# A change to a kernel

A Trainium2 kernel in raw Bass. Each change is traced through the code before it is run; then its result is given, and at the end why.

## The inputs

From the reference program:

~~~python
kernel_name = 'mk_perceiver_d1_seqx_r4_3489e7'
~~~

The reference program's inputs, by name, type and shape:

~~~text
x: float32 [32, 32, 512]
ctx_512: float32 [32, 257, 128]
L0_xattn_Wq: float32 [2048, 512]
L0_xattn_w_kc_q: float32 [16, 128, 384]
L0_xattn_w_kc_kv: float32 [16, 128, 128]
L0_xattn_W_qr: float32 [16, 384, 64]
L0_xattn_W_kr: float32 [16, 128, 64]
L0_xattn_Wo: float32 [512, 2048]
L0_attn_ln_w: float32 [512]
L0_attn_ln_b: float32 [512]
L0_attn_W_in: float32 [512, 2576]
L0_attn_dt_bias: float32 [16]
L0_attn_A_log: float32 [16]
L0_attn_D: float32 [16]
L0_attn_norm_w: float32 [1024]
L0_attn_W_out: float32 [1024, 512]
L0_attn_fc1_w: float32 [512, 2048]
L0_attn_fc1_b: float32 [2048]
L0_attn_fc2_w: float32 [2048, 512]
L0_attn_fc2_b: float32 [512]
L0_ffn_gate_weight: float32 [8, 512]
L0_ffn_gate_w: float32 [8, 352, 512]
L0_ffn_up_w: float32 [8, 352, 512]
L0_ffn_down_w: float32 [8, 512, 352]
L0_ffn_sh_gate_w: float32 [704, 512]
L0_ffn_sh_up_w: float32 [704, 512]
L0_ffn_sh_down_w: float32 [512, 704]
~~~

## The kernel

This version passes the check below. Parts that the changes do not touch are left out, as marked.

~~~python
from contextlib import ExitStack
import concourse.bass as bass
from concourse import mybir
F32 = mybir.dt.float32
F32R = mybir.dt.float32r
U32 = mybir.dt.uint32
ALU = mybir.AluOpType
ACT = mybir.ActivationFunctionType
AX_X = mybir.AxisListType.X
P = 128
B, S, D = 32, 32, 512
L = 257
# ... lines 13 to 15 left out
HALF = 512
NHALF = TOK // HALF
BPT = P // S
H, K, CQ, R = 16, 128, 384, 64
# ... lines 20 to 22 left out
def wait(e, sem, value):
    if isinstance(value, int) and value <= 0:
        return
    e.wait_ge(sem, value)
# ... lines 27 to 30 left out
class Names:
    def __init__(self, nc, ctx, tag, side=None):
        self.nc, self.ctx, self.tag, self.side = nc, ctx, tag, side
    def sb(self, name, shape, dt=F32):
        return self.ctx.enter_context(self.nc.sbuf_tensor(f"{self.tag}_{name}", shape, dt, side=self.side))
    def sem(self, name):
        made = self.nc.alloc_semaphore(f"{self.tag}_{name}")
        SEMAPHORES.append(made)
        return made
# ... lines 40 to 47 left out
class Norm:
# ... lines 49 to 79 left out
    def rows(self, v, t):
        v.wait_ge(self.rstd_done, 1 + t // (TT // 2))
        v.tensor_scalar(self.xn[:, t, :], self.g["x"][:, ORDER[t], :], self.mv[:, t, 0:1], self.rstd[:, t, 0:1],
                        ALU.subtract, ALU.mult).then_inc(self.normed, 1)
    def low_part(self, v, t):
        toks = slice(t * P, (t + 1) * P)
        v.wait_ge(self.hi_done, t + 1)
        v.tensor_tensor(self.g["xT_lo"][:, :, toks], self.bank(t), self.g["xT_hi"][:, :, toks].bitcast(F32),
                        ALU.subtract).then_inc(self.lo_done, 1)
# ... lines 89 to 109 left out
    def high_part(self, act, t):
        act.wait_ge(self.transposed, t + 1)
        act.activation(self.g["xT_hi"][:, :, t * P:(t + 1) * P], self.bank(t), ACT.Copy).then_inc(self.hi_done, 1)
class AffineNorm:
# ... lines 114 to 132 left out
    def rows(self, v, i, r):
# ... lines 134 to 138 left out
        v.tensor_scalar(out, self.g["x"][:, t, :], self.mv[:, t, 0:1], self.rstd[:, t, r:r + 1],
                        ALU.subtract, ALU.mult).then_inc(done, 1)
# ... lines 141 to 157 left out
    def high_part(self, act, i):
        act.wait_ge(self.scaled_ok, DC * (i + 1))
        act.activation(self.columns("xT_hi", i), self.scaled, ACT.Copy).then_inc(self.hi_done, 1)
    def low_part(self, e, i):
        e.wait_ge(self.hi_done, i + 1)
        e.tensor_tensor(self.columns("xT_lo", i), self.scaled, self.columns("xT_hi", i).bitcast(F32), ALU.subtract).then_inc(self.lo_done, 1)
class TileNorm(Norm):
# ... lines 165 to 175 left out
    def rows(self, v, t):
        v.wait_ge(self.rstd_done, t + 1)
        v.tensor_scalar(self.xn[:, t, :], self.g["x"][:, t, :], self.mv[:, t, 0:1], self.rstd[:, t, 0:1],
                        ALU.subtract, ALU.mult).then_inc(self.normed, 1)
# ... lines 180 to 187 left out
    def high_part(self, act, t):
        act.wait_ge(self.transposed, t + 1)
        act.activation(self.columns("xT_hi", t), self.bank(t), ACT.Copy).then_inc(self.hi_done, 1)
    def low_part(self, v, t):
        v.wait_ge(self.hi_done, t + 1)
# ... lines 193 to 198 stand in the diff
def place_of(b):
    return (b + B // 2) % B
def attention_operands(g):
    halves = [g["xT_hi"][:, c, :] for c in range(DC)] + [g["xT_lo"][:, c, :] for c in range(2)]
# ... lines 203 to 205 left out
def heads_programs(nc, d, g, q, G_hi, G_lo, rows, cols):
    psum, x, xT_hi, xT_lo, ident = g["psum"], g["x"], g["xT_hi"], g["xT_lo"], g["ident"]
    NB, AB, XB, RB, KT, GB = 0, 1, 2, 4, 6, 7
    NP = H // 2
    BPP = B // NP
    with ExitStack() as ctx:
        n = Names(nc, ctx, "heads")
        norm = Norm(n, g, q[:, TT:2 * TT, :], loaded=g["x_loaded"], banks=(5, 6))
        wq = n.sb("wq", [P, 2, D])
        kcqT = n.sb("kcqT", [P, 2, QC, P])
        wkr = n.sb("wkr", [2 * R, P])
        kckv = n.sb("kckv", [P, 2, P])
        woT = n.sb("woT", [P, 2, D])
        last = q[:, 2 * TT:, (H - 2) * S:]
# ... lines 220 to 224 left out
        sinb, turn = (a[:].rearrange("p (c k) -> p c k", k=P) for a in (cols, rows))
        cosb = x[:, 3, 2 * P:4 * P].rearrange("p (c k) -> p c k", k=P)
        row, cosr, sinr, t2 = (raw[0:B, i, j, :] for i in range(2) for j in range(2))
        turned = rows[0:B, 0:P]
# ... lines 229 to 241 left out
        g_ready, g_hi_kept, g_kept = (n.sem(k) for k in ("g_ready", "g_hi_kept", "g_kept"))
# ... lines 243 to 246 left out
        kvT_ready, kvT_ok = n.sem("kvT_ready"), n.sem("kvT_ok")
        kv_out = [n.sem(f"kv_out{u}") for u in range(KVB)]
        first_lo, first_q_hi, first_q = n.sem("first_lo"), n.sem("first_q_hi"), n.sem("first_q")
        g["kv_out"] = kv_out
        loaded, rotated, turned_T, kept = n.sem("loaded"), n.sem("rotated"), n.sem("turned_T"), n.sem("kept")
        def gpsimd(pool):
# ... lines 253 to 256 left out
            for b in range(B):
# ... lines 258 to 274 left out
                pool.tensor_tensor(kvr, kvr, tailb[:, b // 2 % 2, b % 2:b % 2 + 1, :].to_broadcast([P, 2, P]),
                                   ALU.subtract).then_inc(rot, 1)
        def sync(sp):
# ... lines 278 to 287 left out
            def load_g(p):
                wait(sp, g_ready, 2 * p)
                sp.dma_start(kckv[:], d["kckv"][2 * p:2 * p + 2].rearrange("u p k -> p u k")).then_inc(g_in, 16)
                sp.dma_start(woT[:], d["woT"][2 * p * P:(2 * p + 2) * P, :].rearrange("(u k) j -> k u j", u=2)).then_inc(g_in, 16)
# ... lines 292 to 323 left out
            load_g(0)
# ... lines 325 to 328 left out
            for p in range(NP):
                contexts(BPP * p)
                if p + 2 < NP:
                    load_n(p + 2)
                contexts(BPP * p + 1)
                contexts(BPP * p + 2)
# ... lines 335 to 342 stand in the diff
                wait(pe, n_kept, p)
                for u in range(2):
                    for c in range(QC):
                        m = pe.matmul(psum[:, NB, u * R:(u + 1) * R], kcqT[:, u, c, :], wqr[:, u, c, :], start=(c == 0), stop=(c == QC - 1))
# ... lines 347 to 356 left out
            def fold_g(h):
                pe.wait_ge(g_in, 32 * (h // 2 + 1))
                wait(pe, g_kept, h)
                pe.matmul(psum[:, GB, :], kckv[:, h % 2, :], woT[:, h % 2, :], start=True, stop=True).then_inc(g_ready, 1)
            def features(p, half):
# ... lines 362 to 365 left out
                cols = slice(half * HALF, (half + 1) * HALF)
                for c in range(DC):
                    m = passes(pe, psum[:, RB + half, :], A_hi[:, c, :], A_lo[:, c, :], xT_hi[:, c, cols], xT_lo[:, c, cols],
                               c == 0, c == DC - 1)
                m.then_inc(r_ready, 1)
            def queries(p, half):
# ... lines 372 to 375 left out
                for i, (k, r) in enumerate(((k_hi, r_hi), (k_hi, r_lo), (k_lo, r_hi))):
                    for u in range(2):
                        own = slice(u * R, (u + 1) * R)
                        m = pe.matmul(psum[:, XB + u, :], k[own, p % 2, :], r[own, half, :], start=(i == 0), stop=(i == 2))
                m.then_inc(q_ready, 1)
            def turn_context(b):
# ... lines 382 to 384 left out
                wait(pe, kvT_ok, b)
                wait(pe, first_lo, min(b - (B - KEPT), 2))
# ... lines 387 to 410 left out
            fold_g(0)
            for p in range(NP):
                if p > 0:
                    features(p, 0)
                    if p + 1 < NP:
                        fold_n(p + 1)
                if p + 1 < NP:
                    turn_context(BPP * p)
                features(p, 1)
                if p + 1 == NP:
                    turn_context(BPP * p)
                turn_context(BPP * p + 1)
                if p + 1 < NP:
# ... lines 424 to 433 stand in the diff
                act.wait_ge(a_ready, p + 1)
                act.activation(A_hi[:], psum[:, AB, :].rearrange("p (c k) -> p c k", c=DC), ACT.Copy).then_inc(a_hi_kept, 1)
                act.wait_ge(a_in, 32 * (p + 1))
                act.activation(k_hi[:, p % 2, :], wkr[:], ACT.Copy).then_inc(k_hi_kept, 1)
            def keep_features(p, half):
                act.wait_ge(r_ready, 2 * p + half + 1)
                act.activation(r_hi[:, half, :], psum[:, RB + half, :], ACT.Copy).then_inc(r_hi_kept, 1)
            def keep_g(h):
                act.wait_ge(g_ready, h + 1)
                act.activation(G_hi[:, h * D:(h + 1) * D], psum[:, GB, :], ACT.Copy).then_inc(g_hi_kept, 1)
            def context_columns(b):
                act.wait_ge(kvT_ready, b + 1)
                act.activation(kvx[:, b % KVB, 1, :, :], psum[:, KT, 0:2 * P].rearrange("p (c k) -> p c k", k=P),
                               ACT.Copy).then_inc(kvT_ok, 1)
            def store_context(b):
                u = b % KVB
                act.wait_ge(kvT_ok, b + 1)
                act.dma_start(d["kv_all"][b], kvx[:, u, :, :, :].rearrange("p a c k -> p (a c k)")).then_inc(kv_out[u], 16)
            def first_columns(s):
                act.wait_ge(kvT_ready, turn_of(s) + 1)
                act.activation(kvT[:, s, 0, :], psum[:, KT, 0:2 * P], ACT.Copy).then_inc(kvT_ok, 1)
            def first_queries(s):
                act.wait_ge(q_kept[0], H)
                act.wait_ge(q_kept[1], H)
                act.activation(q_hi[:, s, :], q[:, place_of(s), :], ACT.Copy).then_inc(first_q_hi, 1)
            def keep_queries(p, half):
                act.wait_ge(q_ready, 2 * p + half + 1)
                act.activation(queries_of(2 * p, half), psum[:, XB, :].rearrange("p (g b s) -> p g b s", g=2, s=S), ACT.Copy).then_inc(q_kept[0], 1)
# ... lines 462 to 470 left out
            keep_g(0)
            for p in range(NP):
                if p > 0:
                    keep_features(p, 0)
                if p + 1 < NP:
# ... lines 476 to 478 left out
                if p + 1 < NP:
                    context_columns(BPP * p + 1)
                    store_context(BPP * p + 1)
                    keep_a(p + 1)
                else:
                    first_columns(0)
# ... lines 485 to 500 stand in the diff
        def vector(v):
            def keep_n(p):
                v.wait_ge(n_ready, p + 1)
                wait(v, a_ready, p)
                v.tensor_copy(N[:], psum[:, NB, 0:2 * R].rearrange("p (u r) -> p u r", u=2)).then_inc(n_kept, 1)
            def split_a(p):
                v.wait_ge(a_hi_kept, p + 1)
                v.tensor_tensor(A_lo[:], psum[:, AB, :].rearrange("p (c k) -> p c k", c=DC), A_hi[:].bitcast(F32),
                                ALU.subtract).then_inc(a_kept, 1)
                v.wait_ge(k_hi_kept, p + 1)
                v.tensor_tensor(k_lo[:, p % 2, :], wkr[:], k_hi[:, p % 2, :].bitcast(F32), ALU.subtract).then_inc(k_kept, 1)
            def split_features(p, half):
                v.wait_ge(r_hi_kept, 2 * p + half + 1)
                v.tensor_tensor(r_lo[:, half, :], psum[:, RB + half, :], r_hi[:, half, :].bitcast(F32), ALU.subtract).then_inc(r_kept, 1)
            def split_g(h):
                v.wait_ge(g_hi_kept, h + 1)
                own = slice(h * D, (h + 1) * D)
                v.tensor_tensor(G_lo[:, own], psum[:, GB, :], G_hi[:, own].bitcast(F32), ALU.subtract).then_inc(g_kept, 1)
# ... lines 519 to 521 left out
            def first_columns(s):
                v.wait_ge(kvT_ok, turn_of(s) + 1)
                v.tensor_tensor(kvT[:, s, 1, :], psum[:, KT, 0:2 * P], kvT[:, s, 0, :].bitcast(F32), ALU.subtract).then_inc(first_lo, 1)
            def first_queries(s):
                v.wait_ge(first_q_hi, s + 1)
                v.tensor_tensor(q_lo[:, s, :], q[:, place_of(s), :], q_hi[:, s, :].bitcast(F32), ALU.subtract).then_inc(first_q, 1)
# ... lines 528 to 538 left out
            for t in range(TT // 2):
                norm.rows(v, t)
# ... lines 541 to 549 left out
            for t in range(TT // 2, norm.LATE):
                norm.rows(v, t)
# ... lines 552 to 555 left out
            split_g(0)
            for p in range(NP):
                if p > 0:
                    split_features(p, 0)
                    if p + 1 < NP:
                        keep_n(p + 1)
                split_features(p, 1)
                if p + 1 < NP:
                    split_a(p + 1)
                else:
                    first_columns(0)
# ... lines 567 to 583 stand in the diff
    NJ = HS // P
    OH = H // BPT
    with ExitStack() as ctx:
        n = Names(nc, ctx, "att")
# ... lines 588 to 591 left out
        norm = AffineNorm(n, {**g, "xT_hi": xT2_hi, "xT_lo": xT2_lo}, 0, once, twice, scaled.rearrange("p (c k) -> p c k", k=P))
        kept = x[:, TT - KEPT:TT, :].rearrange("p u (a k) -> p u a k", a=2)
        low, total, last, scale = (n.sb(k, [P, 2, NJ]) for k in ("low", "total", "last", "scale"))
        cT_hi = n.sb("cT_hi", [P, 2, H, P], F32R)
        cT_lo = [n.sb("cT_lo", [P, H, P], F32R)[:], g["xT_lo"][:, 2:4, :].rearrange("p c (h k) -> p (c h) k", k=P)]
        S_ = n.sem
        rows_in, cols_in = S_("rows_in"), S_("cols_in")
        kv_hi_ok, kv_ok, kvT_hi_ok, kvT_ok = (S_(x) for x in ("kv_hi_ok", "kv_ok", "kvT_hi_ok", "kvT_ok"))
        q_hi_ok, q_ok = S_("q_hi_ok"), S_("q_ok")
        sc_ready, low_ok, exp_ok, last_ok, sum_ok, inv_ok, pr_ok = (S_(x) for x in (
            "sc_ready", "low_ok", "exp_ok", "last_ok", "sum_ok", "inv_ok", "pr_ok"))
        pt_ready, pt_hi_ok, pt_ok = (S_(x) for x in ("pt_ready", "pt_hi_ok", "pt_ok"))
        c_ready, c_hi_ok, c_ok, o_ready, o_ok = (S_(x) for x in ("c_ready", "c_hi_ok", "c_ok", "o_ready", "o_ok"))
        pr_far_ok = S_("pr_far_ok")
        stats_ok, wb_in, power_set = S_("stats_ok"), S_("wb_in"), S_("power_set")
        up_in, up_hi_ok, up_ok = S_("up_in"), S_("up_hi_ok"), S_("up_ok")
# ... lines 608 to 613 stand in the diff
        def scale_bank(s):
            return SC + 2 * ((s + 1) % 2)
        def rows_of(s):
            return kept[:, s, 0, :] if s < KEPT else rows[:]
        def columns_of(s):
            return kept[:, s, 1, :] if s < KEPT else cols[:]
        def scores_of(b, i):
            return psum[:, SC + 2 * (b % 2) + i, :].rearrange("p (j k) -> p j k", k=LM)
# ... lines 622 to 627 stand in the diff
                sp.wait_ge(kv_out[b % KVB], 16 * (b // KVB + 1))
                if s > KEPT:
                    sp.wait_ge(kvT_ok, s - DONE)
                sp.dma_start(cols[:], d["kv_all"][b, :, LM:2 * LM]).then_inc(cols_in, 16)
            def load_rows(s):
                if s > KEPT:
                    sp.wait_ge(kv_ok, s)
                sp.dma_start(rows[:], d["kv_all"][turn_of(s), :, 0:LM]).then_inc(rows_in, 16)
# ... lines 636 to 643 left out
            sp.wait_ge(kvT_ok, KEPT - DONE)
# ... lines 645 to 651 left out
            sp.dma_start(up.raw1[:], d["fc1"][0]).then_inc(up_in, 16)
        def gpsimd(pool):
            def rows_lo(b):
                p = b % 2
                pool.wait_ge(kv_hi_ok, b + 1)
                pool.tensor_tensor(kv[:, p, 1, :], rows_of(b), kv[:, p, 0, :].bitcast(F32), ALU.subtract).then_inc(kv_ok, 1)
            def columns_lo(b):
                p = b % 2
                pool.wait_ge(kvT_hi_ok, b + 1 - DONE)
                pool.tensor_tensor(kvT[:, p, 1, :], columns_of(b), kvT[:, p, 0, :].bitcast(F32), ALU.subtract).then_inc(kvT_ok, 1)
            def queries_lo(b):
                p = b % 2
                pool.wait_ge(q_hi_ok, b + 1 - DONE)
                pool.tensor_tensor(q_lo[:, p, :], q[:, place_of(b), :], q_hi[:, p, :].bitcast(F32), ALU.subtract).then_inc(q_ok, 1)
# ... lines 666 to 669 left out
            pool.wait_ge(heads.rot, B)
# ... lines 671 to 685 left out
        def tensor(pe):
            def scores(b):
                p = b % 2
                if b < DONE:
                    pe.wait_ge(heads.first_q, b + 1)
                    pe.wait_ge(heads.first_lo, b + 1)
                else:
                    pe.wait_ge(q_ok, b + 1 - DONE)
                    pe.wait_ge(kvT_ok, b + 1 - DONE)
                if b - 2 in EARLY:
                    pe.wait_ge(norm.scaled_ok, DC * (EARLY.index(b - 2) + 1))
                for i in range(2):
                    wait(pe, exp_ok, NJ * (b - 2) + 2 * i + 2)
                    for j in (2 * i, 2 * i + 1):
                        rows = slice(j * P, (j + 1) * P)
# ... lines 701 to 706 stand in the diff
                    pe.wait_ge((pr_ok, pr_far_ok)[i], b + 1)
                    for j in (2 * i, 2 * i + 1):
                        for c in range(2):
                            m = pe.transpose(psum[:, PT + c, j * P:(j + 1) * P], pr(b)[:, j, c * P:(c + 1) * P], ident[:])
                m.then_inc(pt_ready, 1)
            def context(b):
                p = b % 2
# ... lines 714 to 719 stand in the diff
                               c == 0, c == 1)
                m.then_inc(c_ready, 1)
# ... lines 722 to 728 stand in the diff
                    m = passes(pe, psum[:, OB, :], cT_hi[:, t % 2, h, :], cT_lo[t % 2][:, h, :], G_hi[:, h * D:(h + 1) * D],
                               G_lo[:, h * D:(h + 1) * D], h == 0, h == H - 1)
                if heads_now[-1] == H - 1:
                    m.then_inc(o_ready, 1)
            for s in range(B + 2 + BPT):
                t, k = divmod(s - BPT - 2, BPT)
                these = [OH * k + i for i in range(OH)]
                if s - 1 in EARLY:
                    pe.wait_ge(exp_ok, NJ * min(s, B))
# ... lines 738 to 743 stand in the diff
                    output(t, these[:OH // 2])
                if 0 <= s - 1 < B:
                    transpose_probs(s - 1)
                if t >= 0:
                    output(t, these[OH // 2:])
        def scalar(act):
            def queries_hi(b):
                wait(act, sc_ready, 2 * (b - 1))
                act.activation(q_hi[:, b % 2, :], q[:, place_of(b), :], ACT.Copy).then_inc(q_hi_ok, 1)
            def rows_hi(b):
                wait(act, rows_in, 16 * (b + 1 - KEPT))
                wait(act, c_ready, b - 1)
                act.activation(kv[:, b % 2, 0, :], rows_of(b), ACT.Copy).then_inc(kv_hi_ok, 1)
            def columns_hi(b):
                wait(act, cols_in, 16 * (b + 1 - KEPT))
                wait(act, sc_ready, 2 * (b - 1))
                act.activation(kvT[:, b % 2, 0, :], columns_of(b), ACT.Copy).then_inc(kvT_hi_ok, 1)
# ... lines 761 to 768 left out
            def probs_hi(b):
                act.wait_ge(pt_ready, b + 1)
                wait(act, c_ready, b)
                for c in range(2):
                    act.activation(pT_hi[:, c, :], psum[:, PT + c, :], ACT.Copy).then_inc(pt_hi_ok, 1)
            def context_hi(b):
                t, u = divmod(b, BPT)
                act.wait_ge(c_ready, b + 1)
# ... lines 777 to 784 stand in the diff
                        act.wait_ge(q_ok, 20 + 1 - DONE)
                    norm.scale(act, EARLY.index(s - 1), scale_bank(s))
                if s < B:
                    exponentials(s, 0)
                if 0 <= s - 2 < B:
# ... lines 790 to 802 left out
            act.activation(up.w1_hi[:, 0, :, :], up.raw1[:], ACT.Copy).then_inc(up_hi_ok, 1)
        def vector(v):
# ... lines 805 to 819 left out
            def probs_lo(b):
                for c in range(2):
                    v.wait_ge(pt_hi_ok, 2 * b + c + 1)
                    v.tensor_tensor(pT_lo[:, c, :], psum[:, PT + c, :], pT_hi[:, c, :].bitcast(F32),
                                    ALU.subtract).then_inc(pt_ok, 1)
            def context_lo(b):
                t, u = divmod(b, BPT)
                cols = slice(u * S, (u + 1) * S)
                v.wait_ge(c_hi_ok, b + 1)
                v.scalar_tensor_tensor(cT_lo[t % 2][:, :, cols], psum[:, CT, :].rearrange("p (h s) -> p h s", s=S), tailT[:, b:b + 1],
                                       cT_hi[:, t % 2, :, cols].bitcast(F32), ALU.add, ALU.subtract).then_inc(c_ok, 1)
            def keep_output(t):
                v.wait_ge(o_ready, t + 1)
                v.wait_ge(g["x_back"], 16 * (TT - 2))
# ... lines 834 to 845 stand in the diff
                    norm.rows(v, EARLY.index(s), 0)
                if s < B:
                    normalise(s, 0)
                if s in EARLY:
                    norm.rows(v, EARLY.index(s), 1)
# ... lines 851 to 856 left out
                if s == B + 2 + BPT - 1:
                    v.wait_ge(up_hi_ok, 1)
                    v.tensor_tensor(up.w1_lo[:, 0, :, :], up.raw1[:], up.w1_hi[:, 0, :, :].bitcast(F32), ALU.subtract).then_inc(up_ok, 1)
# ... lines 860 to 867 left out
def phase_opening(nc, heads, attention):
    with nc.Block() as block:
        @block.gpsimd
        def _(pool):
            heads.gpsimd(pool)
            attention.gpsimd(pool)
        @block.sync
        def _(sp):
            heads.sync(sp)
            attention.sync(sp)
        @block.tensor
        def _(pe):
            heads.tensor(pe)
            attention.tensor(pe)
        @block.scalar
        def _(act):
            heads.scalar(act)
            attention.scalar(act)
        @block.vector
        def _(v):
            heads.vector(v)
            attention.vector(v)
DI, HD, NST, NH, NX = 1024, 64, 64, 16, 4
# ... lines 891 to 906 left out
def scores(pe, g, front, t):
    feat, bank = front.feat, {0: 4, 1: 6}.get(t, 0)
    for m in range(2):
        for b in range(BPT):
            cols = slice(t * P + b * S, t * P + (b + 1) * S)
            for r in range(2):
                rows = slice(64 * r, 64 * (r + 1))
                i = pe.matmul(g["psum"][b * S:(b + 1) * S, bank + r, m * P:(m + 1) * P], feat[rows, B0 + m, cols],
                              feat[rows, C0 + REP * m:C0 + REP * (m + 1), cols], start=True, stop=True)
# ... lines 916 to 920 left out
    v.tensor_tensor(w, g["psum"][:, bank:bank + 2, 0:HALF // 2].rearrange("p r (m q) -> p m r q", m=2), w,
                    ALU.mult).then_inc(front.w_ok, 1)
# ... lines 923 to 925 left out
def project_programs(nc, n, d, g, mlp, feat, xt, bias, cumd, front):
    psum, xT_hi, xT_lo, ident = g["psum"], g["xT_hi"], g["xT_lo"], g["ident"]
# ... lines 928 to 950 left out
    def zero_slots(sp, part, parts):
        if part == 0:
            sp.wait_ge(zero_set, 1)
        for c in range(part, NT, parts):
            rows = d["slot_rows"][c * SLOTS:(c + 1) * SLOTS, :].rearrange("(a p) k -> p a k", p=P)
            sp.dma_start(rows, zeros.rearrange("p (o k) -> p o k", o=1).to_broadcast([P, SLOTS // P, D])).then_inc(zeroed, 16)
# ... lines 957 to 1001 left out
    def tensor(pe):
        def chunk(k, p):
            pe.wait_ge(w_ok, k + 1)
            for half in range(NHALF):
                bank = 2 * p + half
                wait(pe, f_kept, 2 * (k - 2) + half + 1)
                cols = slice(half * HALF, (half + 1) * HALF)
# ... lines 1009 to 1043 left out
    def split_hi(act, k, p):
        act.wait_ge(loaded[p], 16 * (k // 2 + 1))
        wait(act, f_ready, 2 * (k - 1))
        act.activation(w_hi[:, :, slot[p]], raw[:, :, slot[p]], ACT.Copy).then_inc(w_hi_ok, 1)
    def scalar_first(act):
# ... lines 1049 to 1052 left out
        act.activation(wx_hi[:], wx[:], ACT.Copy).then_inc(wx_hi_ok, 1)
    def scalar(act):
        def keep(k, p):
            for half in range(NHALF):
                act.wait_ge(f_ready, 2 * k + half + 1)
                act.activation(feat[:, k, half * HALF:(half + 1) * HALF], psum[:, 2 * p + half, :],
                               ACT.Silu if k >= Z0 else ACT.Copy).then_inc(f_kept, 1)
        for k in range(FEATS):
# ... lines 1061 to 1072 left out
            if k == 5:
                act.wait_ge(cumT_ready, 1)
                act.activation(cumT, psum[0:NH, TR:TR + NHALF, :], ACT.Copy).then_inc(cumT_ok, 1)
            if k - 5 in range(ZC):
# ... lines 1077 to 1081 left out
                act.activation(wo_hi[:, c, :], wo_raw, ACT.Copy, scale=nw[:, c:c + 1]).then_inc(wo_hi_ok, 1)
# ... lines 1083 to 1086 left out
    def split(v, k, p):
        v.wait_ge(w_hi_ok, k + 1)
        v.tensor_tensor(w_lo[:, :, slot[p]], raw[:, :, slot[p]], w_hi[:, :, slot[p]].bitcast(F32),
                        ALU.subtract).then_inc(w_ok, 1)
    def vector_first(v):
# ... lines 1092 to 1094 left out
        v.tensor_tensor(wx_lo[:], wx[:], wx_hi[:].bitcast(F32), ALU.subtract).then_inc(wx_ok, 1)
    def vector(v):
# ... lines 1097 to 1125 left out
        def keep_cum():
# ... lines 1127 to 1130 left out
            v.tensor_tensor(bias[:], lndt[:], sums, ALU.subtract).then_inc(cum_ok, 1)
        for t in range(TT):
            keep_dt(t)
        for k in range(2, FEATS):
# ... lines 1135 to 1139 left out
            if k - 7 in range(ZC):
                c = k - 7
                v.wait_ge(wo_hi_ok, c + 1)
                v.scalar_tensor_tensor(out=wo_lo[:, c, :], in0=wo_raw, scalar=nw[:, c:c + 1], in1=wo_hi[:, c, :].bitcast(F32),
                                       op0=ALU.mult, op1=ALU.subtract).then_inc(wo_ok, 1)
# ... lines 1145 to 1158 left out
def scan_programs(nc, ctx, far, d, g, feat, xt, front):
    psum, x = g["psum"], g["x"]
    SB, YB, OB = 0, 2, 6
# ... lines 1162 to 1206 left out
    def scalar(act):
        for t in range(TT):
            act.wait_ge(y_ok, t + 1)
            wait(act, o_ready, t - 1)
            act.activation(y_hi[:, t % 2, :, :], y[:], ACT.Copy).then_inc(yhi_ok, 1)
# ... lines 1212 to 1228 left out
    def vector(v):
# ... lines 1230 to 1236 left out
        def gated_lo(t):
            v.wait_ge(yhi_ok, t + 1)
            v.tensor_tensor(y_lo[:, t % 2, :, :], y[:], y_hi[:, t % 2, :, :].bitcast(F32), ALU.subtract).then_inc(ylo_ok, 1)
# ... lines 1240 to 1255 left out
    def tensor(pe):
# ... lines 1257 to 1260 left out
        def outputs(t):
# ... lines 1262 to 1264 left out
            for m in range(2):
                for r in range(2):
                    k = 2 * m + r
                    for b in range(BPT):
                        rows = slice(b * S, (b + 1) * S)
# ... lines 1270 to 1306 left out
def phase_mlp(nc, d, g, front, up, norm_rows, make_after):
    psum, x, xT_hi, xT_lo = g["psum"], g["x"], g["xT_hi"], g["xT_lo"]
    F, groups = MC * P, MG
    UP, DN = 0, 4
    with ExitStack() as ctx:
# ... lines 1312 to 1319 left out
        S_ = n.sem
# ... lines 1321 to 1332 left out
        after = make_after(n, own)
# ... lines 1334 to 1369 left out
        def _(act):
            def split(k, p):
                wait(act, dn_ready, TT * (k - 1))
                if not is_first(k):
                    act.wait_ge(in1, 16 * k)
                    act.activation(w1_hi[:, p, :, :], raw1[:], ACT.Copy).then_inc(w_hi_ok, 1)
                act.wait_ge(in2, 16 * (k + 1))
                act.activation(w2_hi[:, p, :, :], raw2[:], ACT.Copy).then_inc(w_hi_ok, 1)
            def half_step(k, p, half):
                for c in range(MC):
# ... lines 1380 to 1388 left out
                    act.activation(h_hi[:, c, half * HALF:(half + 1) * HALF], s1[:, m % 2, :], ACT.Copy).then_inc(hhi_ok, 1)
# ... lines 1390 to 1402 left out
        def _(v):
            def split(k, p):
# ... lines 1405 to 1408 left out
                if not is_first(k):
                    v.wait_ge(w_hi_ok, NWS * k)
                    v.tensor_tensor(w1_lo[:, p, :, :], raw1[:], w1_hi[:, p, :, :].bitcast(F32), ALU.subtract).then_inc(w_ok, 1)
                v.wait_ge(w_hi_ok, NWS * (k + 1) - 1)
                v.tensor_tensor(w2_lo[:, p, :, :], raw2[:], w2_hi[:, p, :, :].bitcast(F32), ALU.subtract).then_inc(w_ok, 1)
            def half_step(k, p, half):
                for c in range(MC):
                    m = half * MC + c
                    v.wait_ge(hhi_ok, U * k + m + 1)
                    v.tensor_tensor(h_lo[:, c, half * HALF:(half + 1) * HALF], s1[:, m % 2, :],
                                    h_hi[:, c, half * HALF:(half + 1) * HALF].bitcast(F32), ALU.subtract).then_inc(h_ok, 1)
# ... lines 1420 to 1441 left out
        def _(pe):
            def group(k, p):
                if not is_first(k):
                    pe.wait_ge(w_ok, NWS * (k + 1) - 1)
                for half in range(NHALF):
                    if is_first(k) and half == NHALF - 1:
                        pe.wait_ge(norm.lo_done, 1)
                    cols = slice(half * HALF, (half + 1) * HALF)
# ... lines 1450 to 1475 left out
SLOTS = P
# ... lines 1477 to 1482 left out
    before = far.sb("before", [P, NE, NE])
# ... lines 1484 to 1487 left out
def route_programs(n, far, d, g):
    psum, xT_hi, xT_lo = g["psum"], g["xT_hi"], g["xT_lo"]
    LTB, LB = 4, 6
    gw, gw_hi, gw_lo, before, steps_of, tile_no, earlier = far.route
# ... lines 1492 to 1512 left out
    def tensor_first(pe, half):
        pe.wait_ge(split, 2)
        cols = slice(half * HALF, (half + 1) * HALF)
# ... lines 1516 to 1537 left out
    def scalar_first(act):
        act.wait_ge(lgT_ready, NHALF)
        act.activation(lgT, psum[0:NE, LTB:LTB + NHALF, :], ACT.Copy).then_inc(lgT_ok, 1)
# ... lines 1541 to 1543 left out
    def vector_first(v):
# ... lines 1545 to 1547 left out
        v.tensor_tensor(gw_lo[:], gw[:], gw_hi[:].bitcast(F32), ALU.subtract).then_inc(split, 1)
# ... lines 1549 to 1640 left out
    far.rows = far.sb("rows", [P, TT, D])
# ... lines 1642 to 1644 left out
def phase_experts(nc, d, g, far, scan):
    psum, x = g["psum"], g["x"]
# ... lines 1647 to 1650 left out
    with ExitStack() as ctx:
# ... lines 1652 to 1660 left out
        rows, passed = far.rows, n.sb("passed", [P, 1])
        S_ = n.sem
# ... lines 1663 to 1718 left out
        def _(pool):
            def split(k):
# ... lines 1721 to 1728 left out
                def low(i):
                    pool.wait_ge(w_hi_ok, NW * (k - 2) + i + 1)
                    if i < 2:
                        pool.tensor_tensor(w1_lo[:, u, i, :, :], raw1[:, i, :, :], w1_hi[:, u, i, :, :].bitcast(F32),
                                           ALU.subtract).then_inc(w_ok, 1)
                    else:
                        pool.tensor_tensor(w2_lo[:, u, 0:2, :], raw2[:, 0:2, :], w2_hi[:, u, 0:2, :].bitcast(F32), ALU.subtract)
                        pool.tensor_tensor(w2_lo[0:WD[2], u, 2, :], raw2[0:WD[2], 2, :], w2_hi[0:WD[2], u, 2, :].bitcast(F32),
                                           ALU.subtract).then_inc(w_ok, 1)
# ... lines 1738 to 1746 left out
            for t in range(TT):
                for i in range(TOP):
                    pool.indirect_dma_start(d["slot_rows"], bass.IndirectOffsetOnAxis(ap=route.slot[:, i, t:t + 1], axis=0),
                                            rows[:, t, :], None).then_inc(scattered, 16)
# ... lines 1751 to 1770 left out
        def _(pe):
# ... lines 1772 to 1805 left out
            def up(j):
# ... lines 1807 to 1858 left out
        def _(act):
# ... lines 1860 to 1863 left out
            def hidden_hi(j):
                act.wait_ge(ht_ready, j + 1)
                wait(act, dn_ready, j)
                act.activation(hT_hi[:], psum[:, HB, 0:NC * P].rearrange("p (c k) -> p c k", k=P), ACT.Copy).then_inc(hhi_ok, 1)
            def rows_hi(r):
                act.wait_ge(xt_ready, r + 1)
                wait(act, u_ready, TT + r - 1)
                act.activation(tT_hi[:, r % 2, :, :], psum[:, XB, :].rearrange("p (c k) -> p c k", k=P), ACT.Copy).then_inc(xhi_ok, 1)
# ... lines 1872 to 1876 left out
            def split(k, i):
                piece_in(act, k, i)
                if i < 2:
                    act.activation(w1_hi[:, k, i, :, :], raw1[:, i, :, :], ACT.Copy).then_inc(first_hi, 1)
                else:
                    act.activation(w2_hi[:, k, 0:2, :], raw2[:, 0:2, :], ACT.Copy)
                    act.activation(w2_hi[0:WD[2], k, 2, :], raw2[0:WD[2], 2, :], ACT.Copy).then_inc(first_hi, 1)
# ... lines 1884 to 1911 left out
        def _(v):
# ... lines 1913 to 1917 left out
            def hidden_lo(j):
                v.wait_ge(hhi_ok, j + 1)
                v.tensor_tensor(hT_lo[:], psum[:, HB, 0:NC * P].rearrange("p (c k) -> p c k", k=P), hT_hi[:].bitcast(F32),
                                ALU.subtract).then_inc(hlo_ok, 1)
            def rows_lo(r):
                v.wait_ge(xhi_ok, r + 1)
                v.tensor_tensor(tT_lo[:, r % 2, :, :], psum[:, XB, :].rearrange("p (c k) -> p c k", k=P),
                                tT_hi[:, r % 2, :, :].bitcast(F32), ALU.subtract).then_inc(xlo_ok, 1)
# ... lines 1926 to 1945 left out
            def split(k, i):
                done = w_ok if k else first_ok
                v.wait_ge(first_hi, NW * k + i + 1)
                if i < 2:
                    v.tensor_tensor(w1_lo[:, k, i, :, :], raw1[:, i, :, :], w1_hi[:, k, i, :, :].bitcast(F32), ALU.subtract).then_inc(done, 1)
                else:
                    v.tensor_tensor(w2_lo[:, k, 0:2, :], raw2[:, 0:2, :], w2_hi[:, k, 0:2, :].bitcast(F32), ALU.subtract)
                    v.tensor_tensor(w2_lo[0:WD[2], k, 2, :], raw2[0:WD[2], 2, :], w2_hi[0:WD[2], k, 2, :].bitcast(F32),
                                    ALU.subtract).then_inc(done, 1)
# ... lines 1955 to 1994 left out
def second_columns(nc, ctx, tag):
    m = Names(nc, ctx, tag, side="right")
    xT_hi, xT_lo = m.sb("xT_hi", [P, DC, TOK], F32R), m.sb("xT_lo", [P, DC, TOK], F32R)
    up = Parts()
    up.w1_hi, up.w1_lo = m.sb("w1_hi", [P, 2, DC, MC * P], F32R), m.sb("w1_lo", [P, 2, DC, MC * P], F32R)
    up.raw1 = m.sb("raw1", [P, DC, MC * P])
    return xT_hi, xT_lo, up
def phase_rest(nc, d, g, edge, xT2_hi, xT2_lo, up):
    kept = ExitStack()
    with ExitStack() as mix:
# ... lines 2005 to 2008 left out
        front.wo_hi, front.wo_lo = a.sb("wo_hi", [P, ZC, D], F32R), a.sb("wo_lo", [P, ZC, D], F32R)
        front.nw, front.mask = a.sb("nw", [P, ZC]), a.sb("mask", [P, S])
        with ExitStack() as early:
            e = Names(nc, early, "early")
# ... lines 2013 to 2016 left out
        with ExitStack() as inner:
            second_columns(nc, inner, "kept")
            g["xT_hi"], g["xT_lo"] = xT2_hi, xT2_lo
            once, twice, scaled = (feat[:, 0, i * D:(i + 1) * D] if i < 2 else feat[:, 1, 0:D] for i in range(3))
            phase_mlp(nc, d, g, front, up, norm_rows=(once, twice, scaled.rearrange("p (c k) -> p c k", k=P)),
# ... lines 2022 to 2028 left out
def more_layout(w):
# ... lines 2030 to 2037 left out
    cols = np.array([[h * HD + i for h in pair for i in range(HD)] for pair in order])
    feats = [cp[:, c] for c in cols] + [bp[:, :P], bp[:, P:]] + [z[:, c] for c in cols]
    t = np.arange(P)
    mask = np.where((t[:, None] // S == t[None, :] // S) & (t[:, None] <= t[None, :]), 0.0, -1e30).astype(f32)
    per = lambda a: a[cols].T
    diagonal = np.zeros((P, NH, S), f32)
    diagonal[t, :, t % S] = w["L0_attn_D"]
    return {
# ... lines 2046 to 2053 left out
        "w_out": w["L0_attn_W_out"][cols],
        "fc1": w["L0_attn_fc1_w"].reshape(DC, P, MG, MC * P).transpose(2, 1, 0, 3),
        "fc1_b": w["L0_attn_fc1_b"].reshape(MG, MC, P).transpose(2, 0, 1),
        "fc2": w["L0_attn_fc2_w"].reshape(MG, MC, P, D).transpose(0, 2, 1, 3),
        "fc2_b": np.tile(w["L0_attn_fc2_b"], (P, 1)),
        "gate_weight": chunk_k(w["L0_ffn_gate_weight"].T),
        "before": np.tile((np.arange(NE)[None, :] < np.arange(NE)[:, None]).astype(f32)[None], (P, 1, 1)),
# ... lines 2061 to 2065 left out
        "ed": np.concatenate([w["L0_ffn_sh_down_w"].T.reshape(NSH, FE, D), w["L0_ffn_down_w"].transpose(0, 2, 1)]),
    }
def experts_in(routed, shared):
    import numpy as np
    a = np.concatenate([shared.reshape(NSH, FE, D), routed])
    return a.transpose(0, 2, 1).reshape(NEX, DC, P, FE).transpose(0, 2, 1, 3)
def build(nc, d):
    SEMAPHORES.clear()
    with ExitStack() as top:
        n = Names(nc, top, "all")
        d["tail_rows"] = nc.dram_tensor("tail_rows", [B, P], F32, kind="Internal").ap()
        d["kv_all"] = nc.dram_tensor("kv_all", [B, P, 4 * P], F32, kind="Internal").ap()
        d["slot_rows"], d["slot_out"] = (nc.dram_tensor(k, [NT * SLOTS, D], F32, kind="Internal").ap() for k in ("slot_rows", "slot_out"))
        g = {"psum": top.enter_context(nc.psum_tensor("psum", [P, 8, 512], F32)),
             "x": n.sb("x", [P, TT, D]), "ident": n.sb("ident", [P, P]), "stats": n.sb("stats", [P, TT, 6]),
# ... lines 2081 to 2083 left out
        edge = ExitStack()
        at_end = Names(nc, edge, "edge", side="right")
        g["wb"], g["power"] = at_end.sb("wb", [P, 2, DC]), at_end.sb("power", [P, 2])
        with ExitStack() as ctx:
            xT2_hi, xT2_lo, up = second_columns(nc, ctx, "second")
# ... lines 2089 to 2101 stand in the diff
def kernel(**inputs):
    import numpy as np
    import concourse.bacc as bacc
    from concourse.bass_utils import run_bass_kernel_spmd as run
    w = {k: np.asarray(v) for k, v in inputs.items()}
# ... lines 2107 to 2111 left out
    t = {
        "x": w["x"].reshape(TOK, D),
# ... lines 2114 to 2119 left out
        "kcqT": w["L0_xattn_w_kc_q"].transpose(0, 2, 1).reshape(H, QC, P, P).transpose(0, 2, 1, 3),
        "wqr": w["L0_xattn_W_qr"].reshape(H, QC, P, R).transpose(0, 2, 1, 3),
        "wkrT": w["L0_xattn_W_kr"].transpose(0, 2, 1),
        "kckv": w["L0_xattn_w_kc_kv"],
        "woT": w["L0_xattn_Wo"].T,
# ... lines 2125 to 2131 left out
    d["out"] = nc.dram_tensor("out", (TOK, D), F32, kind="ExternalOutput").ap()
    build(nc, d)
    r = run(nc, [arrays], core_ids=[0])
    return r.results[0]["out"].reshape(B, S, D)
~~~

## The check

Each version is built for the chip and then run in the instruction-level simulator with its race detector on. The run must end, and the outputs must be finite and agree with the reference within bounds. A version can fail by a data race, a semaphore race, a deadlock, NaN or inf, wrong values, a read of memory that it has not written, or a refusal by the build. The simulator fills memory that was never written with NaN and refuses most reads of bytes that still belong to an earlier tile.

## Change 1, to the kernel above

~~~diff
--- before.py
+++ after.py
@@ -193,6 +193,7 @@
         v.tensor_tensor(self.columns("xT_lo", t), self.bank(t), self.columns("xT_hi", t).bitcast(F32),
                         ALU.subtract).then_inc(self.lo_done, 1)
 KEPT = 4
+LATE_G = H // 2
 EARLY = (18, 20, 22, 24, 26, 30, 34)
 def turn_of(b):
     return (b - KEPT) % B
@@ -335,8 +336,8 @@
                 if p + 2 < NP:
                     load_a(p + 2)
                 contexts(BPP * p + 3)
-                if p + 1 < NP:
-                    load_g(p + 1)
+                if p % 2 == 0 and p + 2 < LATE_G:
+                    load_g(p // 2 + 1)
         def tensor(pe):
             def fold_n(p):
                 pe.wait_ge(n_in, 48 * (p + 1))
@@ -424,10 +425,10 @@
                     fold_a(p + 1)
                 if p > 0:
                     queries(p, 0)
-                    fold_g(2 * p)
                 turn_context(BPP * p + 2)
                 queries(p, 1)
-                fold_g(2 * p + 1)
+                if p + 1 < LATE_G:
+                    fold_g(p + 1)
                 turn_context(BPP * p + 3)
         def scalar(act):
             def keep_a(p):
@@ -485,16 +486,15 @@
                     first_columns(1)
                 if p > 0:
                     keep_queries(p, 0)
-                    keep_g(2 * p)
                 context_columns(BPP * p + 2)
                 if p + 1 < NP:
                     store_context(BPP * p + 2)
                 keep_queries(p, 1)
                 if p + 1 == NP:
                     first_queries(0)
-                keep_g(2 * p + 1)
-                if p + 1 == NP:
                     first_queries(1)
+                if p + 1 < LATE_G:
+                    keep_g(p + 1)
                 context_columns(BPP * p + 3)
                 if p + 1 < NP:
                     store_context(BPP * p + 3)
@@ -567,17 +567,17 @@
                     first_columns(1)
                 if p > 0:
                     keep_queries(p, 0)
-                    split_g(2 * p)
                 keep_queries(p, 1)
                 if p + 1 == NP:
                     first_queries(0)
-                split_g(2 * p + 1)
+                if p + 1 < LATE_G:
+                    split_g(p + 1)
             first_queries(1)
     made = Parts()
     made.gpsimd, made.sync, made.tensor, made.scalar, made.vector = gpsimd, sync, tensor, scalar, vector
     made.rot, made.kvT_ok, made.g_kept, made.kept, made.first_lo, made.first_q = rot, kvT_ok, g_kept, kept, first_lo, first_q
     return made
-def attention_programs(nc, d, g, q, G_hi, G_lo, rows, cols, xT2_hi, xT2_lo, up, heads):
+def attention_programs(nc, d, g, q, G_hi, G_lo, late_raw, rows, cols, xT2_hi, xT2_lo, up, heads):
     psum, x, ident, tailT = g["psum"], g["x"], g["ident"], g["tailT"]
     SC, PT, CT, OB = 0, 4, 6, 7
     LM = 2 * P
@@ -608,6 +608,16 @@
         def pair(t3, b, i):
             return t3[:, b % 2, 2 * i:2 * i + 2]
         DONE = 2
+        late_in, wide_in = S_("late_in"), S_("wide_in")
+        late_ready, late_hi_ok, late_ok = S_("late_ready"), S_("late_hi_ok"), S_("late_ok")
+        LATE_AT = ((0, 1), (2, 3), (4,), (5,), (6,), (7,))
+        NLATE = H - LATE_G
+        kckv, woT = (a[:, LATE_G * D:].rearrange("p (u j) -> p u j", j=D) for a in late_raw)
+        kckv = kckv[:, :, 0:P]
+        def late_bank(i):
+            return CT if i in (1, 3) else OB
+        def late_columns(i):
+            return slice((LATE_G + i) * D, (LATE_G + i + 1) * D)
         MOST = 2.0 ** 126
         def pr(b):
             return pr_odd[b // (B // 2)] if b % 2 else pr_even[:]
@@ -622,6 +632,10 @@
         def sync(sp):
             kv_out = g["kv_out"]
             KVB = len(kv_out)
+            sp.dma_start(kckv, d["kckv"][LATE_G:H].rearrange("u p k -> p u k")).then_inc(late_in, 16)
+            for i in range(0, NLATE, 2):
+                sp.dma_start(woT[:, i:i + 2, :], d["woT"][(LATE_G + i) * P:(LATE_G + i + 2) * P, :]
+                             .rearrange("(u k) j -> k u j", u=2)).then_inc(wide_in, 16)
             sp.wait_ge(heads.rot, B)
             def load_columns(s):
                 b = turn_of(s)
@@ -701,6 +715,16 @@
                         m = passes(pe, scores_of(b, i)[:, j % 2, :], q_hi[:, p, rows], q_lo[:, p, rows],
                                    kvT[:, p, 0, :], kvT[:, p, 1, :], True, True)
                     m.then_inc(sc_ready, 1)
+            def late_fold(i):
+                if i == 0:
+                    pe.wait_ge(late_in, 16)
+                    pe.wait_ge(heads.g_kept, LATE_G)
+                if i == 1:
+                    pe.wait_ge(heads.kvT_ok, B)
+                    pe.wait_ge(heads.first_lo, 2)
+                pe.wait_ge(wide_in, 16 * (i // 2 + 1))
+                wait(pe, late_ok, i - 1 if i < 5 else i)
+                pe.matmul(psum[:, late_bank(i), :], kckv[:, i, :], woT[:, i, :], start=True, stop=True).then_inc(late_ready, 1)
             def transpose_probs(b):
                 wait(pe, pt_ok, 2 * b)
                 for i in range(2):
@@ -714,6 +738,8 @@
                 pe.wait_ge(kv_ok, b + 1)
                 pe.wait_ge(pt_ok, 2 * (b + 1))
                 wait(pe, c_ok, b)
+                if b == 0:
+                    pe.wait_ge(late_ok, 4)
                 for c in range(2):
                     keys = slice(c * P, (c + 1) * P)
                     m = passes(pe, psum[:, CT, :], kv[:, p, 0, keys], kv[:, p, 1, keys], pT_hi[:, c, :], pT_lo[:, c, :],
@@ -722,7 +748,7 @@
             def output(t, heads_now):
                 if heads_now[0] == 0:
                     if t == 0:
-                        pe.wait_ge(heads.g_kept, H)
+                        pe.wait_ge(late_ok, NLATE)
                     pe.wait_ge(c_ok, BPT * (t + 1))
                     wait(pe, o_ok, t)
                 for h in heads_now:
@@ -738,6 +764,9 @@
                     norm.transpose(pe, EARLY.index(s - 1), scale_bank(s))
                 if s < B:
                     scores(s)
+                if s < len(LATE_AT):
+                    for i in LATE_AT[s]:
+                        late_fold(i)
                 if 0 <= s - 2 < B:
                     context(s - 2)
                 if t >= 0:
@@ -777,8 +806,14 @@
                 wait(act, o_ready, t - 1)
                 act.activation(cT_hi[:, t % 2, :, u * S:(u + 1) * S], psum[:, CT, :].rearrange("p (h s) -> p h s", s=S),
                                ACT.Identity, bias=tailT[:, b:b + 1]).then_inc(c_hi_ok, 1)
+            def late_hi(i):
+                act.wait_ge(late_ready, i + 1)
+                act.activation(G_hi[:, late_columns(i)], psum[:, late_bank(i), :], ACT.Copy).then_inc(late_hi_ok, 1)
             act.wait_ge(heads.kvT_ok, B)
             for s in range(B + 2 + BPT):
+                if 0 <= s - 1 < len(LATE_AT):
+                    for i in LATE_AT[s - 1]:
+                        late_hi(i)
                 if s - 1 in EARLY:
                     if s - 1 == EARLY[0]:
                         act.wait_ge(wb_in, 16)
@@ -834,12 +869,19 @@
                 v.tensor_tensor(x[:, t, :], x[:, t, :], psum[:, OB, :], ALU.add).then_inc(o_ok, 1)
                 v.wait_ge(o_ok, t + 1)
                 v.bn_stats(g["stats"][:, t, :], x[:, t, :]).then_inc(stats_ok, 1)
+            def late_lo(i):
+                v.wait_ge(late_hi_ok, i + 1)
+                v.tensor_tensor(G_lo[:, late_columns(i)], psum[:, late_bank(i), :], G_hi[:, late_columns(i)].bitcast(F32),
+                                ALU.subtract).then_inc(late_ok, 1)
             v.wait_ge(heads.kept, 1)
             for s in range(B + 2 + BPT):
                 t, k = divmod(s - BPT - 2, BPT)
                 if s < B:
                     maxima(s, 0)
                     maxima(s, 1)
+                if 0 <= s - 1 < len(LATE_AT):
+                    for i in LATE_AT[s - 1]:
+                        late_lo(i)
                 if s in EARLY:
                     if s == EARLY[0]:
                         v.wait_ge(q_ok, 19 + 1 - DONE)
@@ -2089,13 +2131,15 @@
         with ExitStack() as ctx:
             a = Names(nc, ctx, "q")
             q = Names(nc, ctx, "queries", side="right").sb("q", [P, B, HS])
+            with ExitStack() as early:
+                late_raw = [Names(nc, early, "late").sb(k, [P, H * D]) for k in ("kckv", "woT")]
             G_hi, G_lo = a.sb("G_hi", [P, H * D], F32R), a.sb("G_lo", [P, H * D], F32R)
             rows, cols = a.sb("rows", [P, 2 * P]), a.sb("cols", [P, 2 * P])
             with ExitStack() as inner:
                 m = Names(nc, inner, "first")
                 g["xT_hi"], g["xT_lo"] = m.sb("xT_hi", [P, DC, TOK], F32R), m.sb("xT_lo", [P, DC, TOK], F32R)
                 heads = heads_programs(nc, d, g, q, G_hi, G_lo, rows, cols)
-                attention = attention_programs(nc, d, g, q, G_hi, G_lo, rows, cols, xT2_hi, xT2_lo, up, heads)
+                attention = attention_programs(nc, d, g, q, G_hi, G_lo, late_raw, rows, cols, xT2_hi, xT2_lo, up, heads)
                 phase_opening(nc, heads, attention)
         clear_semaphores(nc)
         phase_rest(nc, d, g, edge, xT2_hi, xT2_lo, up)
~~~

### Trace

1. Hunks in order.
- `LATE_G = H // 2` = 8; `NP` = 8.
- Heads sync: `load_g` now at p = 0, 2, 4, giving `load_g(1..3)`; `g_in`, `g_ready`.
- Heads tensor, scalar, vector: `fold_g`, `keep_g`, `split_g` once per trip, heads p+1 for p = 0..6; bank GB = 7; `g_kept`.
- Attention: new semaphores `late_in`, `wide_in`, `late_ready`, `late_hi_ok`, `late_ok`; views `kckv`, `woT` on `late_raw[:, 8*D:]`; `late_bank` is CT = 6 for i = 1, 3, else OB = 7.
- Attention sync: five DMAs ahead of `sp.wait_ge(heads.rot, B)`; four of them increment `wide_in`.
- Tensor: `late_fold(i)` after `scores(s)`; `context(0)` waits `late_ok >= 4`; `output(0)` waits `late_ok >= 8`.
- Scalar `late_hi`, vector `late_lo`: write `G_hi`, `G_lo` columns of heads 8..15.
- `build`: `late_raw` allocated and freed just before `G_hi`, `G_lo`.

2. Heads counts. Folds are head 0 before the loop and heads 1..7 at p = 0..6, so `g_ready`, `g_hi_kept` and `g_kept` end at 8, matching `pe.wait_ge(heads.g_kept, LATE_G)`. `fold_g(h)` waits `g_in >= 32 * (h // 2 + 1)`; h = 7 needs 128, which the four loads supply. `load_g(1)` is issued at p = 0 and waits `g_ready >= 2`, so folds 0 and 1 have read `kckv` and `woT`. `load_g(2)` at p = 2 waits 4 (fold 3, PE trip 2). `load_g(3)` at p = 4 waits 6 (fold 5, PE trip 4). Each load follows `contexts(BPP * p + 3)` of the trip whose fold it awaits, as before. Only one pair of DMAs is outstanding on `g_in` when a fold waits for it, so these waits stay unambiguous.

3. Removed waits. `split_g(2p)` and `keep_g(2p)` carried waits on `g_hi_kept` and `g_ready` only, which guard bank 7 and `G_hi`. `fold_g(h)` still has `wait(pe, g_kept, h)` before overwriting bank 7. In trip 7 no fold exists, and `first_queries` keeps its own waits on `q_kept` and `first_q_hi`. Nothing printed leaned on the removed lines.

4. Aliasing. Both `late_raw` tensors are [128, 8192] fp32, 32 KiB per partition, freed before `G_hi` and `G_lo` of the same size are allocated. The allocator is not printed; the layout suggests `kckv` lies on `G_hi` and `woT` on `G_lo`, with no growth in space. On that reading the DMAs write columns 4096 upward, while heads writes `G_hi[:, h * D:(h + 1) * D]` for h up to 7, columns below 4096. The ranges are disjoint. `late_hi(i)` overwrites the slot that holds `kckv[:, i, :]` after `late_ready >= i + 1`, the completion of the only matmul reading it. `late_lo(i)` overwrites `woT[:, i, :]` after `late_hi_ok >= i + 1`. `output` reads these columns as `G_hi` and `G_lo` after both wrote them under those names. `late_fold` reads under the names the DMAs wrote. Whether names of a freed tensor are accepted is behaviour of the builder that is not printed, and no verdict rests on it.

5. `late_in`. One DMA, one wait `pe.wait_ge(late_in, 16)`; the full count means all data landed. Shapes: source [128, 8, 128], destination `kckv[:, :, 0:P]` [128, 8, 128]. Closed.

6. `wide_in`. The loop `for i in range(0, NLATE, 2)` issues four DMAs, i = 0, 2, 4, 6, each `.then_inc(wide_in, 16)`, with no wait between them. Shapes agree: [128, 2, 512] on both sides, rows 1024 to 2047 of `woT`. The waits are `pe.wait_ge(wide_in, 16 * (i // 2 + 1))`: 16 for i = 0, 1; 32 for i = 2, 3; 48 for i = 4, 5; 64 for i = 6, 7. Does 16 mean that the first DMA has landed? The Trainium skill, "DMA: Bandwidth & Descriptors", states that each of up to 16 engines posts its own +1, that completion is not first-in first-out per issuing engine, and that with two DMAs in flight on one semaphore a wait can pass on the later DMA's increments. The value 16 can therefore be made up of increments from all four transfers. The same holds for 32 and 48. Only 64 is unambiguous.

7. Does another line order all four DMAs before the wait at 16? Before it, `late_fold(0)` waits `late_in >= 16` and `heads.g_kept >= 8`. The `kckv` DMA is issued before the four, so its completion says nothing of them. `g_kept` comes from the vector engine in heads trip 6. `scores(0)` waits `first_q` and `first_lo`, also from heads. The later sync loads signal `cols_in` and `rows_in`; for s < KEPT = 4 `columns_hi` has `16 * (b + 1 - KEPT)` at or below 0, so nothing from them reaches PE at s = 0. No printed line closes the question. `fold_g` differs: its wait of 32 per pair takes the full count of everything outstanding. The wait at 16 in `late_fold(0)`, at s = 0, can be met by different increments on every run, and the matmul's read of `woT[:, 0, :]` is unordered only as a result of it.

8. PSUM banks. Sequence: i = 0 bank 7, 1 bank 6, 2 bank 7, 3 bank 6, 4 to 7 bank 7. Fold 0 follows `g_kept >= 8`, the last read of GB = 7. Fold 1 waits `kvT_ok >= 32` and `first_lo >= 2`, the printed readers of KT = 6. `wait(pe, late_ok, i - 1 if i < 5 else i)`: i = 2 waits 1 (bank 7 freed by `late_lo(0)`), i = 3 waits 2 (bank 6 freed by `late_lo(1)`), i = 4 waits 3 (`late_lo(2)`), i = 5 waits 5, i = 7 waits 7. `context(0)` at s = 2 waits 4, so `late_lo(3)` has left bank 6. `output(0)` at s = 6 waits 8 before writing bank 7. ACT and DVE take each bank in turn through `late_hi_ok`. All reuses are ordered.

9. Deadlock check. PE at s = 1 runs `scores(1)`, then fold 2 needing `late_lo(0)`. ACT runs `late_hi(0)`, `late_hi(1)` at the top of its s = 1. DVE at s = 1 runs `maxima(1, ·)` and then `late_lo(0)`, `late_lo(1)`; `scores(1)` is already issued. PE at s = 2 runs `scores(2)`, fold 4 (needs `late_lo(2)`, DVE s = 2, after `maxima(2)`), then `context(0)`. `scores(2)` needs `q_ok` and `kvT_ok`; the scalar lines 790 to 802 that schedule their producers are left out. Fold 7 at s = 5 needs `late_lo(6)`, DVE s = 5, after `late_hi(6)` at ACT's s = 5, after fold 6 at s = 4. The printed lines show no cycle.

10. Operands. The matmul takes fp32 SBUF operands [128, 128] and [128, 512] into one bank, the form of `fold_g`. `late_hi` and `late_lo` have one PSUM input each. Five semaphores are added; the total cannot be formed from the printed lines.

11. Weighing. Counts, banks and aliased ranges close. The fault present on every schedule is `wide_in`: four DMAs in flight on one semaphore, with partial waits at 16, 32 and 48. It is first met in `late_fold(0)`. A report of the resulting read of `woT` as a data race ranks second, and an objection to the freed `late_raw` names third. The forecast is a semaphore race on `wide_in`.

Verdict before the run: it fails with a semaphore race (chance of passing: 14 in 100).

### Result

The version failed with a semaphore race.

~~~text
SemaphoreRace: PE (I-1852) waits for semaphore $204 att_wide_in >= 16, which can be met by SP (I-911) (incremented it to 16) and also by SP (I-914) (incremented it to 64): on hardware the wait may pass after either.
~~~

## Trying a fix

Step 6 found this fault: the 16 and 64 on att_wide_in are the first and fourth of its four unordered transfers, and PE waits in late_fold. Only the full count identifies landed data; waiting for it mends 32 and 48 too and adds no semaphore.

~~~diff
--- before.py
+++ after.py
@@ -723,5 +723,5 @@
                     pe.wait_ge(heads.kvT_ok, B)
                     pe.wait_ge(heads.first_lo, 2)
-                pe.wait_ge(wide_in, 16 * (i // 2 + 1))
+                pe.wait_ge(wide_in, 16 * (NLATE // 2))
                 wait(pe, late_ok, i - 1 if i < 5 else i)
                 pe.matmul(psum[:, late_bank(i), :], kckv[:, i, :], woT[:, i, :], start=True, stop=True).then_inc(late_ready, 1)
~~~

NLATE is 8, so every wait asks for 64, the sum of all four increments of 16; no uncounted increment remains. The four DMAs are issued with no wait between them, so PE's wait adds no cycle there. No semaphore or space is added. The remaining risk is a hidden fault, chiefly the upper halves of G_hi and G_lo that likely lie under late_raw and may have users in left-out lines. A pass is the likelier result. Chance of passing: 80 in 100.

The patched version passed the check.

The run confirms that waiting for all four `woT` transfers satisfies the check; the patched version was not run on a chip. The patch cures the fault but adds more order than needed: folds 0 to 5 now also wait for later transfers that they do not read. The forecast's worry about users under `late_raw` was a guess at left-out lines.

## Why change 1 failed

The rule comes from the Trainium skill, "DMA: Bandwidth & Descriptors": up to 16 engines each post +1 independently, so transfers in flight on one semaphore can fill each other's count. On a chip the matmul could read `woT[:, 0, :]` before it has fully landed and give wrong `G_hi` and `G_lo` columns (not run). Before the change every head came through `load_g`, where `fold_g` waits for the full count of both DMAs and `wait(sp, g_ready, 2 * p)` holds back the next pair.

The trace in hindsight. Step 6 decided it, and step 7 showed that no printed wait orders the transfers before `late_fold(0)`; both hold. One detail of step 9 is wrong: `q_ok` and `kvT_ok` are incremented by `queries_lo` and `columns_lo` in the gpsimd program, while the scalar program produces only the `q_hi_ok` and `kvT_hi_ok` that they wait for. Step 4 guessed the unprinted allocator's placement of `late_raw`, step 9 rested on left-out lines, and step 10 could not total the semaphores. The patched version keeps `late_raw`, the banks, the placement of the folds and the number of semaphores, so those doubts close for the build and the simulator, not for the chip. The second-ranked `woT` read followed from the shared semaphore and is ordered in the patched version.

To carry over. When a change puts several DMAs on one semaphore, check for each wait that every increment that it does not count is ordered after the wait or after the increments that it counts. Where one is ordered after neither, a wait for a partial count does not identify which transfer landed.
